# A change to a kernel

A Trainium2 kernel in raw Bass. Each change is traced through the code before it is run; then its result is given, and at the end why.

## The inputs

From the reference program:

~~~python
kernel_name = 'mk_gnn_ffn_d2_gnn_r32_1cc710'
~~~

The reference program's inputs, by name, type and shape:

~~~text
x: float32 [3125, 256]
src: int32 [50000]
dst: int32 [50000]
edge_weight: float32 [50000]
L0_gnn_weight: float32 [256, 256]
L0_gnn_bias: float32 [256]
L0_ffn_W_gat: float32 [256, 16]
L0_ffn_att_src: float32 [4, 4]
L0_ffn_att_dst: float32 [4, 4]
L0_ffn_b_gat: float32 [16]
L0_ffn_ln_gamma: float32 [16]
L0_ffn_ln_beta: float32 [16]
L0_ffn_W1: float32 [4, 256, 512]
L0_ffn_b1: float32 [4, 512]
L0_ffn_W2: float32 [4, 512, 256]
L0_ffn_b2: float32 [4, 256]
L0_ffn_edge_index: int32 [2, 32768]
L1_gnn_W1: float32 [256, 256]
L1_gnn_as1: float32 [4, 64]
L1_gnn_ad1: float32 [4, 64]
L1_gnn_b1: float32 [256]
L1_gnn_W2: float32 [256, 256]
L1_gnn_as2: float32 [4, 64]
L1_gnn_ad2: float32 [4, 64]
L1_gnn_b2: float32 [256]
L1_gnn_WN: float32 [256, 256]
L1_gnn_asN: float32 [4, 64]
L1_gnn_adN: float32 [4, 64]
L1_gnn_bN: float32 [256]
L1_ffn_Wr: float32 [256, 8]
L1_ffn_br: float32 [8]
L1_ffn_W1: float32 [8, 256, 512]
L1_ffn_b1: float32 [8, 512]
L1_ffn_W2: float32 [8, 512, 256]
L1_ffn_b2: float32 [8, 256]
L1_ffn_gamma: float32 [256]
L1_ffn_beta: float32 [256]
~~~

## The kernel

This version passes the check below. Parts that the changes do not touch are left out, as marked.

~~~python
from contextlib import ExitStack
from types import SimpleNamespace
import concourse.bass as bass
from concourse import mybir
P = 128
N = 3125
D = 256
E = 50000
EG = 32768
NT = (N + P - 1) // P
LAST = N - (NT - 1) * P
ET = 4
CH = ET * P
F = 512
COPIES = 8
GN = 5
# ... lines 17 to 30 left out
class Chain:
    def __init__(self, eng, sem):
        self.eng, self.sem, self.n, self.base, self.i, self.per = eng, sem, 0, 0, None, 0
    def enter(self, i, per):
        self.i, self.per, self.base, self.n = i, per, self.base + self.n, 0
    def leave(self, trips):
        assert self.n == self.per, (self.n, self.per)
        self.i, self.base, self.n = None, self.base + self.per * trips, 0
    def next(self, ins):
        ins.then_inc(self.sem, 1)
        self.n += 1
        at = self.base + self.n
        self.eng.wait_ge(self.sem, at if self.i is None else self.i * self.per + at)
def setup(nc, block, m, x_in):
    made, loaded, zeroed, iotas = m.sem("const_made"), m.sem("x_loaded"), m.sem("x_zeroed"), m.sem("iota_made")
    steps = m.sem("setup_steps")
    @block.gpsimd
    def _(pool):
        nc.gpsimd.memset(m.ident[:, :], 0.0).then_inc(made, 1)
        nc.gpsimd.memset(m.before[:, :], 1.0).then_inc(made, 1)
# ... lines 51 to 53 left out
        pool.wait_ge(made, 2)
        nc.gpsimd.affine_select(out=m.ident[:, :], in_=m.ident[:, :], compare_op=ALU.not_equal, fill=1.0, base=0,
                                pattern=[[-1, P]], channel_multiplier=1).then_inc(made, 1)
        nc.gpsimd.affine_select(out=m.before[:, :], in_=m.before[:, :], compare_op=ALU.is_gt, fill=0.0, base=0,
                                pattern=[[1, P]], channel_multiplier=-1).then_inc(made, 1)
        pool.wait_ge(made, 4)
# ... lines 60 to 79 left out
def sort_edges(nc, block, m, name, key_in, val_in, w_in, nch, rec_dram, rec, bucket):
# ... lines 81 to 83 left out
    assert pf * fc == edges and fc % COPIES == 0
    ncol = nch * ET
    dummy = P * ncol
    half = COPIES // 2
    trips = fc // COPIES
    loaded, cleared, rec_filled, passed = (m.sem(f"{name}_{s}") for s in ("loaded", "cleared", "recfilled", "passed"))
    steps, ends, sums, placed, staged, back = (m.sem(f"{name}_{s}") for s in ("steps", "ends", "sums", "placed", "staged", "back"))
    sent = [m.dma_sem(f"{name}_sent{s}") for s in range(2)]
    key, hi, val = m.sort_key[:, 0:fc], m.sort_hi[:, 0:fc], m.sort_val[:, 0:fc]
    w, lo_f, val_f = m.sort_w[:, 0:fc], m.sort_lo_f[:, 0:fc], m.sort_val_f[:, 0:fc]
    lo_i, place, row = m.sort_lo[:, 0:fc], m.sort_place[:, 0:fc], m.sort_row[:, 0:fc]
# ... lines 95 to 98 left out
    total, nchunk, cend, add = small[:, 3, 0:NT], small[:, 4, 0:NT], small[:, 5, 0:NT], small[:, 6, 0:NT]
    total_i = m.sort_small_i[:, :]
    ps_before, ps_total = m.psum[0][:, 0:NT], m.psum[0][:, 64:64 + NT]
    parts = m.work[:, 0:COPIES * 3 * ncol].rearrange("p (k c) -> p k c", k=COPIES)
    @block.sync
    def _(sp):
# ... lines 105 to 107 left out
        if w_in is not None:
            sp.dma_start(w[0:pf, :], w_in.rearrange("(p f) -> p f", f=fc)).then_inc(loaded, 16)
        for k in range(COPIES):
            sp.dma_start(rec_dram[k][0:dummy, :].rearrange("(p c) k -> p (c k)", p=P), m.work[:, 0:3 * ncol]).then_inc(rec_filled, 16)
        for s in range(2):
            sp.wait_ge(sent[s], trips * half * 16)
        for k in range(COPIES):
            sp.dma_start(parts[:, k, :], rec_dram[k][0:dummy, :].rearrange("(p c) k -> p (c k)", p=P)).then_inc(back, 16)
    @block.tensor
    def _(pe):
        pe.wait_ge(ends, 1)
        nc.tensor.matmul(ps_before, m.before[:, :], own, start=True, stop=True)
        nc.tensor.matmul(ps_total, m.ones[:, :], own, start=True, stop=True).then_inc(sums, 1)
    @block.vector
    def _(dve):
        chain = Chain(dve, steps)
        nc.vector.memset(key, NT * P)
        nc.vector.memset(val, 0)
        nc.vector.memset(w, 0.0)
        nc.vector.memset(prev, 0.0)
        nc.vector.memset(m.work[:, 0:3 * ncol], 0.0).then_inc(cleared, 1)
        dve.wait_ge(cleared, 1)
        dve.wait_ge(loaded, 48 if w_in is not None else 32)
        nc.vector.tensor_scalar(lo_i, key, P - 1, None, ALU.bitwise_and)
        chain.next(nc.vector.tensor_scalar(place, key, 7, None, ALU.logical_shift_right))
        chain.next(nc.vector.tensor_copy(hi, place))
        chain.next(nc.vector.tensor_tensor(mask, hi.unsqueeze(1).to_broadcast([P, NT, fc]),
                                           m.iota[:, 0:NT].unsqueeze(2).to_broadcast([P, NT, fc]), ALU.is_equal))
        dve.wait_ge(rec_filled, 16 * COPIES)
        flat = m.work[:, 10000:15000].bitcast(BF16)[:, 0:NT * fc]
        chain.next(nc.vector.tensor_tensor_scan(m.work[:, 0:NT * fc], m.ones[:, 0:1].to_broadcast([P, NT * fc]), flat,
                                                0.0, ALU.mult, ALU.add))
        chain.next(nc.vector.tensor_copy(cum, count[:, :, fc - 1]))
        nc.vector.tensor_copy(prev[:, 1:NT], cum[:, 0:NT - 1]).then_inc(placed, 1)
        dve.wait_ge(placed, 1)
        nc.vector.tensor_tensor(own, cum, prev[:, 0:NT], ALU.subtract).then_inc(ends, 1)
        dve.wait_ge(sums, 1)
        chain.next(nc.vector.tensor_scalar(total, ps_total, float(CH - 1), None, ALU.add))
        chain.next(nc.vector.tensor_copy(total_i, total))
        chain.next(nc.vector.tensor_scalar(total_i, total_i, 9, None, ALU.logical_shift_right))
        chain.next(nc.vector.tensor_copy(nchunk, total_i))
        chain.next(nc.vector.tensor_tensor_scan(cend, m.ones[:, 0:NT], nchunk, 0.0, ALU.mult, ALU.add))
        chain.next(nc.vector.tensor_tensor(add, cend, nchunk, ALU.subtract))
        chain.next(nc.vector.scalar_tensor_tensor(add, add, float(CH), ps_before, ALU.mult, ALU.add))
        chain.next(nc.vector.tensor_tensor(add, add, prev[:, 0:NT], ALU.subtract))
        chain.next(nc.vector.tensor_scalar(add, add, -1.0, None, ALU.add))
        chain.next(nc.vector.tensor_tensor(count, count, add.unsqueeze(2).to_broadcast([P, NT, fc]), ALU.add))
        chain.next(nc.vector.tensor_tensor(count, count, mask, ALU.mult))
        chain.next(nc.vector.tensor_reduce(hi, count.rearrange("p b f -> p f b"), AX.X, ALU.add))
        chain.next(nc.vector.tensor_copy(place, hi))
        nc.vector.tensor_scalar(m.sort_hi2[:, 0:fc], key, float(NT * P), m.dummy[:, 0:1] if nch == NCH else m.dummy[:, 1:2], ALU.is_ge, ALU.mult)
        chain.next(nc.vector.tensor_scalar(row, place, P - 1, None, ALU.bitwise_and))
        chain.next(nc.vector.tensor_scalar(place, place, 7, None, ALU.logical_shift_right))
        chain.next(nc.vector.scalar_tensor_tensor(hi, row, float(ncol), place, ALU.mult, ALU.add))
        chain.next(nc.vector.tensor_tensor(row, hi, m.sort_hi2[:, 0:fc], ALU.add))
        cmp = m.work[:, 0:NT * nch].rearrange("p (c b) -> p c b", b=NT)
        chain.next(nc.vector.tensor_tensor(cmp, cend.unsqueeze(1).to_broadcast([P, nch, NT]),
                                           m.iotac[:, 0:nch].unsqueeze(2).to_broadcast([P, nch, NT]), ALU.is_le))
        chain.next(nc.vector.tensor_reduce(m.sort_hi2[:, 0:nch], cmp, AX.X, ALU.add))
# ... lines 167 to 179 stand in the diff
        chain.next(nc.vector.tensor_copy(m.small[:, 0:1], m.ones[:, 0:1]))
        for k in range(0, COPIES, 4):
            chain.next(nc.vector.tensor_tensor(parts[:, k, :], parts[:, k, :], parts[:, k + 2, :], ALU.add))
        chain.next(nc.vector.tensor_tensor(rec, parts[:, 0, :], parts[:, 4, :], ALU.add))
        low = rec.rearrange("p (c k) -> p c k", k=3)[:, :, 0]
        chain.next(nc.vector.tensor_scalar(low, low, -1.0, None, ALU.add))
    @block.gpsimd
    def _(pool):
        pool.wait_ge(rec_filled, 16 * COPIES)
        with pool.Fori(0, trips) as i:
            for s in range(2):
                pool.wait_ge(staged, i * 2 + s + 1)
                pool.sem_inc(passed, 1)
                for f in range(half):
                    nc.gpsimd.indirect_dma_start(
                        out=rec_dram[s * half + f], out_offset=bass.IndirectOffsetOnAxis(ap=m.stage_row[s][:, f:f + 1], axis=0),
                        in_=m.stage_rec[s][:, f, :], in_offset=None).then_inc(sent[s], 16)
def norm_rows(nc, block, m, name, src, dst, tiles=NT):
    steps, var_ready, std_ready = m.sem(f"{name}_steps"), m.sem(f"{name}_var"), m.sem(f"{name}_std")
    square = m.work[:, 0:tiles * D].rearrange("p (t d) -> p t d", t=tiles)
    mean, var, std = (m.stats[:, k, 0:tiles] for k in range(3))
    def wide(a):
        return a.unsqueeze(2).to_broadcast([P, tiles, D])
    @block.vector
    def _(dve):
        chain = Chain(dve, steps)
        chain.next(nc.vector.tensor_reduce(mean, src, AX.X, ALU.add))
        chain.next(nc.vector.tensor_scalar(mean, mean, 1.0 / D, None, ALU.mult))
        chain.next(nc.vector.tensor_tensor(dst, src, wide(mean), ALU.subtract))
        chain.next(nc.vector.tensor_tensor(square, dst, dst, ALU.mult))
        chain.next(nc.vector.tensor_reduce(var, square, AX.X, ALU.add))
        nc.vector.tensor_scalar(var, var, 1.0 / D, LN_EPS, ALU.mult, ALU.add).then_inc(var_ready, 1)
        dve.wait_ge(std_ready, 1)
        chain.next(nc.vector.reciprocal(std, std))
        chain.next(nc.vector.tensor_tensor(dst, dst, wide(std), ALU.mult))
    @block.scalar
    def _(act):
        act.wait_ge(var_ready, 1)
        nc.scalar.activation(std, var, ACT.Sqrt).then_inc(std_ready, 1)
def project(nc, block, m, name, w_in, width, src, table, att_src=None, att_dst=None, keep_t=None):
    dh = width // HEADS
    rw = width + 2 * HEADS if att_src is not None else width
    staged, turned, turned_sb, done, taken, rows, stored, w_loaded, mult = (
        m.sem(f"{name}_{s}") for s in ("staged", "turned", "turnedsb", "done", "taken", "rows", "stored", "wloaded", "mult"))
    xs, xt = m.slot_x, m.slot_xt
    TB = 3
    ps_t = [m.psum[j % TB][:, 0:2 * P].rearrange("p (k n) -> p k n", k=2) for j in range(GN)]
    ps_h = [m.psum[TB + j][:, 0:width] for j in range(GN)]
    wt = m.w_mat[:, :, 0:width]
    acc = m.acc
    trips = NT // GN
    @block.sync
    def _(sp):
        sp.dma_start(wt, w_in.rearrange("(k p) n -> p k n", p=P)).then_inc(w_loaded, 16)
        if att_src is not None:
            sp.dma_start(m.att[:, 0, 0:width], att_src.rearrange("h c -> (h c)").partition_broadcast(P)).then_inc(w_loaded, 16)
# ... lines 236 to 283 stand in the diff
                heads = acc[:, t, 0:width + HEADS].rearrange("p (h w) -> p h w", h=HEADS)
                prod, sm = m.prod, m.small
                nc.vector.tensor_scalar(heads[:, :, 0:dh], ps_h[j].rearrange("p (h c) -> p h c", h=HEADS), 0.0, None, ALU.add)
# ... lines 287 to 293 stand in the diff
                dve.wait_ge(rows, t + 1)
                chain.next(nc.vector.tensor_tensor(sm[:, 0:HEADS], m.state[:, t, 0:HEADS], acc[:, t, width + HEADS:rw], ALU.add))
                chain.next(nc.vector.scalar_tensor_tensor(m.state[:, t, HEADS:2 * HEADS], sm[:, 0:HEADS], 0.2, sm[:, 0:HEADS],
                                                          ALU.mult, ALU.max))
        chain.leave(trips)
def sum_edges(nc, block, m, name, table, rec, bucket, nch):
    passed, copied, staged, hot, summed, taken, out = (m.sem(f"{name}_{s}") for s in ("passed", "copied", "staged", "hot", "summed", "taken", "out"))
    landed = [m.dma_sem(f"{name}_landed{s}") for s in range(2)]
    rows = [m.rows[s][:, :, 0:D] for s in range(2)]
    ps = [m.psum[s][:, 0:D] for s in range(2)]
    nrec = ET * 3
    @block.vector
    def _(dve):
        def stage(c, s, first):
            nc.vector.tensor_scalar(m.stage[s][:, :, :].rearrange("p t k -> p (t k)"), rec[:, bass.ds(c * nrec, nrec)], 0.0, None, ALU.add).then_inc(copied, 1)
            dve.wait_ge(copied, c + 1)
            nc.vector.tensor_copy(m.stage_idx[s][:, :], m.stage[s][:, :, 1]).then_inc(staged, 1)
            for t in range(ET):
                ins = nc.vector.tensor_scalar(m.hot[s][:, t, :], m.iota[:, :], m.stage[s][:, t, 0:1], m.stage[s][:, t, 2:3],
                                              ALU.is_equal, ALU.mult)
            ins.then_inc(hot, 1)
# ... lines 315 to 322 stand in the diff
            stage(s, s, True)
        with dve.Fori(0, nch // 2 - 1) as i:
            for s in range(2):
                take(i * 2 + s, s)
                stage(i * 2 + (2 + s), s, False)
        for s in range(2):
            take(nch - 2 + s, s)
    @block.gpsimd
    def _(pool):
        with pool.Fori(0, nch // 2) as i:
            for s in range(2):
                pool.wait_ge(staged, i * 2 + s + 1)
                pool.sem_inc(passed, 1)
                for t in range(ET):
                    nc.gpsimd.indirect_dma_start(
                        out=rows[s][:, t, :], out_offset=None, in_=table,
                        in_offset=bass.IndirectOffsetOnAxis(ap=m.stage_idx[s][:, t:t + 1], axis=0)).then_inc(landed[s], 16)
    @block.tensor
    def _(pe):
        with pe.Fori(0, nch // 2) as i:
            for s in range(2):
                pe.wait_ge(hot, i * 2 + s + 1)
                pe.wait_ge(landed[s], i * (16 * ET) + 16 * ET)
                for t in range(ET):
                    ins = nc.tensor.matmul(ps[s], m.hot[s][:, t, :], rows[s][:, t, :], start=t == 0, stop=t == ET - 1)
                ins.then_inc(summed, 1)
def attend_edges(nc, block, m, name, width, table, rec, bucket, nch):
    dh = width // HEADS
    w1 = dh + 1
    hw = HEADS * w1
    rw = hw + HEADS
    nrec = ET * 3
    SL = 3
    s_ = lambda n: m.sem(f"{name}_{n}")
    passed, copied, staged, hot, pen_r, hott, hott_sb, best, best_t, top, spread, score, wexp, shrink, scaled, summed, taken, chain_s = (
        s_(n) for n in ("passed", "copied", "staged", "hot", "pen", "hott", "hottsb", "best", "bestt", "top", "spread", "score", "wexp",
                        "shrink", "scaled", "summed", "taken", "chain"))
    landed = [m.dma_sem(f"{name}_landed{s}") for s in range(SL)]
    rows = [m.rows[s][:, :, 0:rw] for s in range(SL)]
    ps_hott, ps_best, ps_spread = m.psum[0], m.psum[1], m.psum[2]
    ps_sum = [m.psum[3 + s][:, 0:hw] for s in range(2)]
    trips = nch // 6
    @block.gpsimd
    def _(pool):
        with pool.Fori(0, nch // SL) as i:
            for s in range(SL):
                pool.wait_ge(staged, i * SL + s + 1)
                pool.sem_inc(passed, 1)
                for t in range(ET):
                    nc.gpsimd.indirect_dma_start(
                        out=rows[s][:, t, :], out_offset=None, in_=table,
                        in_offset=bass.IndirectOffsetOnAxis(ap=m.stage_idx[s][:, t:t + 1], axis=0)).then_inc(landed[s], 16)
    @block.vector
    def _(dve):
        chain = Chain(dve, chain_s)
        def stage(c, s):
            nc.vector.tensor_scalar(m.stage[s][:, :, :].rearrange("p t k -> p (t k)"), rec[:, bass.ds(c * nrec, nrec)], 0.0, None, ALU.add).then_inc(copied, 1)
            dve.wait_ge(copied, c + 1)
            nc.vector.tensor_copy(m.stage_idx[s][:, :], m.stage[s][:, :, 1]).then_inc(staged, 1)
            nc.vector.tensor_tensor(m.hot[s][:, :, :], m.iota[:, :].unsqueeze(1).to_broadcast([P, ET, P]),
                                    m.stage[s][:, :, 0:1].to_broadcast([P, ET, P]), ALU.is_equal).then_inc(hot, 1)
        def maximum(c, s, i3, z):
# ... lines 385 to 387 left out
            for t in range(ET):
                for h in range(HEADS):
                    a = rows[s][:, t, hw + h:hw + h + 1]
# ... lines 391 to 398 left out
        def load_bucket(c):
            return dve.value_load(bucket[0:1, bass.ds(c, 1)], min_val=0, max_val=NT)
# ... lines 401 to 412 left out
        def scores(c, s, z):
# ... lines 414 to 417 left out
            chain.next(nc.vector.tensor_tensor(v, rows[s][:, :, hw:rw], sp[:, :, 0:4], ALU.add))
# ... lines 419 to 421 left out
        def scale(c, s, z):
            dve.wait_ge(wexp, c + 1)
            nc.vector.tensor_tensor(
                m.msg[z][:, 0:ET * hw].rearrange("p (t h w) -> p t h w", t=ET, h=HEADS),
                rows[s][:, :, 0:hw].rearrange("p t (h w) -> p t h w", h=HEADS),
                m.wexp[z][:, :].rearrange("p (t h) -> p t h", t=ET).unsqueeze(3).to_broadcast([P, ET, HEADS, w1]),
                ALU.mult).then_inc(scaled, 1)
        def take(b, c, z):
# ... lines 430 to 434 left out
            nc.vector.tensor_tensor(acc, acc, ps_sum[z], ALU.add).then_inc(taken, 1)
            dve.wait_ge(taken, c + 1)
        def body(c, k, i3, first=False, last2=False, last=False):
# ... lines 438 to 446 left out
            if not (last or last2):
                stage(c + 2, (s + 2) % 3)
# ... lines 449 to 451 left out
        stage(0, 0)
        stage(1, 1)
# ... lines 454 to 456 left out
        per = 3 + 5 + 3 + 1
        with dve.Fori(0, trips - 2) as i:
            chain.enter(i, 6 * per)
            for k in range(6):
                body(i * 6 + (6 + k), k, i * 2 + (2 + k // 3))
        chain.leave(trips - 2)
# ... lines 463 to 467 left out
    def _(act):
# ... lines 469 to 484 left out
        with act.Fori(0, trips - 2) as i:
# ... lines 486 to 494 left out
    def _(pe):
# ... lines 496 to 513 left out
        def sums(c, s, z):
            pe.wait_ge(scaled, c + 1)
            if not isinstance(c, int) or c >= 2:
                pe.wait_ge(taken, c + (-1))
# ... lines 518 to 533 left out
        with pe.Fori(0, trips - 2) as i:
# ... lines 535 to 576 left out
def gate_nodes(nc, block, m, name, b_in, gamma_in, beta_in):
# ... lines 578 to 580 left out
    at = [0]
    def take(*shape):
# ... lines 583 to 585 left out
        v = m.work[:, at[0]:at[0] + n]
        at[0] += n
# ... lines 588 to 591 left out
    sc = take(NT * NE).rearrange("p (t e) -> p t e", t=NT)
    rank = take(NT * NE).rearrange("p (t e) -> p t e", t=NT)
    gt = take(NT * NE * NE).rearrange("p (t i j) -> p t i j", t=NT, i=NE)
    eq = take(NT * NE * NE).rearrange("p (t i j) -> p t i j", t=NT, i=NE)
    def wide(a, w=W):
        return a.unsqueeze(2).to_broadcast([P, NT, w])
    def par(k):
        return m.bias[:, k * W:(k + 1) * W].unsqueeze(1).to_broadcast([P, NT, W])
    @block.sync
    def _(sp):
        for k, a in enumerate((b_in, gamma_in, beta_in)):
            sp.dma_start(m.bias[:, k * W:(k + 1) * W], a.partition_broadcast(P)).then_inc(loaded, 16)
    @block.vector
    def _(dve):
        chain = Chain(dve, steps)
        attended(nc, m, chain, W, agg)
        dve.wait_ge(loaded, 48)
        chain.next(nc.vector.tensor_tensor(agg, agg, par(0), ALU.add))
        chain.next(nc.vector.tensor_reduce(mean, agg, AX.X, ALU.add))
        chain.next(nc.vector.tensor_scalar(mean, mean, 1.0 / W, None, ALU.mult))
        chain.next(nc.vector.tensor_tensor(agg, agg, wide(mean), ALU.subtract))
        chain.next(nc.vector.tensor_tensor(sq, agg, agg, ALU.mult))
        chain.next(nc.vector.tensor_reduce(var, sq, AX.X, ALU.add))
        nc.vector.tensor_scalar(var, var, 1.0 / W, LN_EPS, ALU.mult, ALU.add).then_inc(var_ready, 1)
        dve.wait_ge(std_ready, 1)
        chain.next(nc.vector.reciprocal(std, std))
        chain.next(nc.vector.tensor_tensor(agg, agg, wide(std), ALU.mult))
        chain.next(nc.vector.tensor_tensor(agg, agg, par(1), ALU.mult))
        chain.next(nc.vector.tensor_tensor(agg, agg, par(2), ALU.add))
        chain.next(nc.vector.tensor_reduce(sc, agg.rearrange("p t (h e) -> p t e h", h=HEADS), AX.X, ALU.add))
        chain.next(nc.vector.tensor_scalar(sc, sc, 1.0 / HEADS, None, ALU.mult))
        rank_of(nc, m, chain, sc, gt, eq, rank, NE, NT)
        chain.next(nc.vector.tensor_reduce(top, sc, AX.X, ALU.max))
        nc.vector.tensor_tensor(sc, sc, wide(top, NE), ALU.subtract).then_inc(to_exp, 1)
        chain.next(nc.vector.tensor_scalar(rank, rank, 2.0, None, ALU.is_lt))
        dve.wait_ge(exped, 1)
        chain.next(nc.vector.tensor_tensor(sc, sc, rank, ALU.mult))
        chain.next(nc.vector.tensor_reduce(tot, sc, AX.X, ALU.add))
        chain.next(nc.vector.reciprocal(tot, tot))
        chain.next(nc.vector.tensor_tensor(m.gates[:, :, :].rearrange("p e t -> p t e"), sc, wide(tot, NE), ALU.mult))
    @block.scalar
    def _(act):
        act.wait_ge(var_ready, 1)
        nc.scalar.activation(std, var, ACT.Sqrt).then_inc(std_ready, 1)
        act.wait_ge(to_exp, 1)
        nc.scalar.activation(sc, sc, ACT.Exp).then_inc(exped, 1)
def rank_of(nc, m, chain, sc, gt, eq, rank, ne, nt):
    at_j = sc.unsqueeze(2).to_broadcast([P, nt, ne, ne])
    at_i = sc.unsqueeze(3).to_broadcast([P, nt, ne, ne])
    chain.next(nc.vector.tensor_tensor(gt, at_j, at_i, ALU.is_gt))
    chain.next(nc.vector.tensor_tensor(eq, at_j, at_i, ALU.is_equal))
    chain.next(nc.vector.tensor_tensor(eq, eq, m.lower[:, 0:ne, 0:ne].unsqueeze(1).to_broadcast([P, nt, ne, ne]), ALU.mult))
    chain.next(nc.vector.tensor_tensor(gt, gt, eq, ALU.add))
    chain.next(nc.vector.tensor_reduce(rank, gt, AX.X, ALU.add))
def turn_rows(nc, block, m, name):
    staged, turned, out = m.sem(f"{name}_staged"), m.sem(f"{name}_turned"), m.sem(f"{name}_out")
# ... lines 648 to 666 stand in the diff
def route(nc, block, m, name, wr_in, br_in, w1_in, b1_in, w2_in, b2_in):
    NE = 8
    capacity = float(-(-int(N * 1.25) // NE))
    assert capacity == 489.0
    loaded, steps, summed, mean_in, logits_in, e1, e1d, e2, e2d, e3, e3d, index, wide_in = (
        m.sem(f"{name}_{s}") for s in ("loaded", "steps", "summed", "mean", "logits", "e1", "e1d", "e2", "e2d", "e3", "e3d",
                                       "index", "wide"))
    got = m.dma_sem(f"{name}_got")
    work = m.work
    colsum = work[:, 12000:12000 + D]
    mu = work[:, 12256:12258]
    muw = work[:, 12300:12300 + 2 * P].rearrange("p (k n) -> p k n", k=2)
    wr = work[:, 12600:12600 + 2 * NE].rearrange("p (k e) -> p k e", k=2)
    br = work[:, 12620:12620 + NE]
    rw, ex, scl = work[:, 12640:12648], work[:, 12650:12658], work[:, 12660:12668]
    top, tot = work[:, 12670:12671], work[:, 12671:12672]
    gt = work[:, 12700:12764].rearrange("p (t i j) -> p t i j", t=1, i=NE)
    eq = work[:, 12764:12828].rearrange("p (t i j) -> p t i j", t=1, i=NE)
    rank = work[:, 12830:12838]
    sel, val, num = work[:, 12840:12848], work[:, 12850:12852], work[:, 12852:12854]
    diff = work[:, 12854:12855]
    ps_mean, ps_logit = m.psum[6][:, 0:2], m.psum[7][:, 0:NE]
    offs = work[:, 12860:12874]
    offs_i = m.expert_rows
    @block.sync
    def _(sp):
        sp.dma_start(wr, wr_in.rearrange("(k p) e -> p k e", p=P)).then_inc(loaded, 16)
        sp.dma_start(br, br_in.partition_broadcast(P)).then_inc(loaded, 16)
    @block.tensor
    def _(pe):
        pe.wait_ge(summed, 1)
        for k in range(2):
            nc.tensor.matmul(ps_mean[:, k:k + 1], colsum[:, k * P:(k + 1) * P], m.ones[:, 0:1], start=True, stop=False)
            ins = nc.tensor.matmul(ps_mean[:, k:k + 1], m.xn[0:LAST, NT - 1, k * P:(k + 1) * P], m.ones[0:LAST, 0:1], start=False, stop=True)
        ins.then_inc(mean_in, 1)
        pe.wait_ge(wide_in, 1)
        pe.wait_ge(loaded, 32)
        for k in range(2):
            ins = nc.tensor.matmul(ps_logit, muw[:, k, :], wr[:, k, :], start=k == 0, stop=k == 1)
        ins.then_inc(logits_in, 1)
    @block.vector
    def _(dve):
        chain = Chain(dve, steps)
        nc.vector.tensor_reduce(colsum, m.xn[:, 0:NT - 1, :].rearrange("p t d -> p d t"), AX.X, ALU.add).then_inc(summed, 1)
        dve.wait_ge(mean_in, 1)
        chain.next(nc.vector.tensor_scalar(mu, ps_mean, 1.0 / N, None, ALU.mult))
        nc.vector.tensor_copy(muw, mu.unsqueeze(2).to_broadcast([P, 2, P])).then_inc(wide_in, 1)
        dve.wait_ge(logits_in, 1)
        chain.next(nc.vector.tensor_tensor(rw, ps_logit, br, ALU.add))
        for n, (ready, done) in enumerate(((e1, e1d), (e2, e2d))):
            chain.next(nc.vector.tensor_reduce(top, rw, AX.X, ALU.max))
            nc.vector.tensor_scalar(rw, rw, top, None, ALU.subtract).then_inc(ready, 1)
            dve.wait_ge(done, 1)
            chain.next(nc.vector.tensor_reduce(tot, ex, AX.X, ALU.add))
            chain.next(nc.vector.reciprocal(tot, tot))
            chain.next(nc.vector.tensor_scalar(rw, ex, tot, None, ALU.mult))
# ... lines 723 to 728 left out
        for k in range(2):
            chain.next(nc.vector.tensor_scalar(sel, rank, float(k), None, ALU.is_equal))
            chain.next(nc.vector.tensor_tensor(ex, sel, rw, ALU.mult))
            chain.next(nc.vector.tensor_reduce(val[:, k:k + 1], ex, AX.X, ALU.add))
            chain.next(nc.vector.tensor_tensor(ex, sel, m.iota[:, 0:NE], ALU.mult))
            chain.next(nc.vector.tensor_reduce(num[:, k:k + 1], ex, AX.X, ALU.add))
        nc.vector.tensor_tensor(diff, val[:, 1:2], val[:, 0:1], ALU.subtract).then_inc(e3, 1)
        dve.wait_ge(e3d, 1)
        chain.next(nc.vector.tensor_scalar(tot, diff, 1.0, None, ALU.add))
        chain.next(nc.vector.reciprocal(tot, tot))
        chain.next(nc.vector.tensor_copy(m.gates[:, 0, :], tot.to_broadcast([P, NT])))
        chain.next(nc.vector.tensor_tensor(tot, tot, diff, ALU.mult))
        chain.next(nc.vector.tensor_copy(m.gates[:, 1, :], tot.to_broadcast([P, NT])))
        for k in range(2):
            for c in range(2):
                chain.next(nc.vector.tensor_scalar(offs[:, 7 * k + c:7 * k + c + 1], num[:, k:k + 1], float(D), float(c * P), ALU.mult, ALU.add))
            for c in range(4):
                chain.next(nc.vector.tensor_scalar(offs[:, 7 * k + 2 + c:7 * k + 3 + c], num[:, k:k + 1], float(F), float(c * P), ALU.mult, ALU.add))
            chain.next(nc.vector.tensor_tensor(offs[:, 7 * k:7 * k + 6], offs[:, 7 * k:7 * k + 6], m.pid[:, 0:1].to_broadcast([P, 6]), ALU.add))
            chain.next(nc.vector.tensor_copy(offs[:, 7 * k + 6:7 * k + 7], num[:, k:k + 1]))
        nc.vector.tensor_copy(offs_i[:, :], offs).then_inc(index, 1)
    @block.scalar
    def _(act):
        for ready, done in ((e1, e1d), (e2, e2d)):
            act.wait_ge(ready, 1)
            nc.scalar.activation(ex, rw, ACT.Exp).then_inc(done, 1)
        act.wait_ge(e3, 1)
        nc.scalar.activation(diff, diff, ACT.Exp).then_inc(e3d, 1)
    @block.gpsimd
    def _(pool):
        def gather(out, table, col):
            nc.gpsimd.indirect_dma_start(out=out, out_offset=None, in_=table,
                                         in_offset=bass.IndirectOffsetOnAxis(ap=offs_i[:, col:col + 1], axis=0)).then_inc(got, 16)
        pool.wait_ge(index, 1)
        for k in range(2):
            for c in range(2):
                gather(m.w1[k][:, c, :], w1_in.rearrange("e d f -> (e d) f"), 7 * k + c)
            for c in range(4):
                gather(m.w2[k][:, c, :], w2_in.rearrange("e f d -> (e f) d"), 7 * k + 2 + c)
                gather(m.b1[k][:, c:c + 1], b1_in.rearrange("e (f o) -> (e f) o", o=1), 7 * k + 2 + c)
            gather(m.b2[k][:, :], b2_in, 7 * k + 6)
        pool.wait_ge(got, 2 * 11 * 16)
def experts(nc, block, m, name, ne, out, params=None):
    loaded = [m.sem(f"{name}_loaded{s}") for s in range(2)]
    hidden, gelud, made, added = (m.sem(f"{name}_{s}") for s in ("hidden", "gelud", "made", "added"))
    half = GN * P // 2
    ps_h = [m.psum_all[:, 2 * b:2 * b + 2, 0:half] for b in range(2)]
    ps_y = [m.psum[4 + j % 4][:, 0:D] for j in range(GN)]
    trips = NT // GN
    KF = F // P
    ht = m.work[:, 0:KF * GN * P].rearrange("p (k n) -> p k n", k=KF)
    @block.sync
    def _(sp):
        if params is not None:
            w1_in, b1_in, w2_in, b2_in = params
# ... lines 784 to 790 stand in the diff
                    sp.dma_start(m.b1[s][:, :], b1_in[e].rearrange("(k p) -> p k", p=P)).then_inc(loaded[s], 16)
# ... lines 792 to 797 stand in the diff
                pe.wait_ge(loaded[s], 64 * (e // 2 + 1))
# ... lines 799 to 839 stand in the diff
    loaded, steps, made, stored = m.sem("fin_loaded"), m.sem("fin_steps"), m.sem("fin_made"), m.sem("fin_stored")
    @block.sync
    def _(sp):
        sp.dma_start(m.bias[:, :], gamma_in.partition_broadcast(P)).then_inc(loaded, 16)
        sp.dma_start(m.prod[:, 0, :], beta_in.partition_broadcast(P)).then_inc(loaded, 16)
        sp.wait_ge(made, 1)
        sp.dma_start(y_out[0:(NT - 1) * P, :].rearrange("(t p) d -> p t d", p=P), m.xn[:, 0:NT - 1, :]).then_inc(stored, 16)
        sp.dma_start(y_out[(NT - 1) * P:N, :], m.xn[0:LAST, NT - 1, :]).then_inc(stored, 16)
        sp.wait_ge(stored, 32)
    @block.vector
    def _(dve):
        chain = Chain(dve, steps)
        dve.wait_ge(loaded, 32)
        chain.next(nc.vector.tensor_tensor(m.x[:, :, :], m.x[:, :, :], m.prod[:, 0, :].unsqueeze(1).to_broadcast([P, NT, D]), ALU.add))
        chain.next(nc.vector.tensor_tensor(m.xn[:, :, :], m.xn[:, :, :], m.bias[:, :].unsqueeze(1).to_broadcast([P, NT, D]), ALU.mult))
        nc.vector.tensor_tensor(m.xn[:, :, :], m.xn[:, :, :], m.x[:, :, :], ALU.add).then_inc(made, 1)
def memory(nc, ctx):
    m = SimpleNamespace(turn=0, semaphores=None)
    def sb(name, shape, dt=F32):
        return ctx.enter_context(nc.sbuf_tensor(name, shape, dt))
    m.dma_sem = lambda name: ctx.enter_context(nc.semaphore(name))
    m.x = sb("x", [P, NT, D])
    m.xn = sb("xn", [P, NT, D])
    m.xt = sb("xt", [P, 2, NT * P])
    m.hidden = m.xt[:, :, :].rearrange("p k n -> p (k n)").rearrange("p (t d) -> p t d", t=NT)
    m.acc = sb("acc", [P, NT + 1, D + 2 * HEADS])
    m.state = sb("state", [P, NT + 1, 2 * HEADS])
    m.den = sb("den", [P, NT, HEADS])
    m.work = sb("work", [P, 15000])
    m.rec = [sb(f"rec{k}", [P, n * ET * 3]) for k, n in enumerate((NCH, NCHG, NCH))]
    m.bucket = [sb(f"bucket{k}", [P, n], I32) for k, n in enumerate((NCH, NCHG, NCH))]
    flat = m.xt[:, :, :].rearrange("p k n -> p (k n)")
    cols = [flat[:, 400 * k:400 * (k + 1)] for k in range(10)]
    m.sort_key, m.sort_val, m.sort_lo, m.sort_place, m.sort_row = (c.bitcast(I32) for c in cols[0:5])
    m.sort_hi, m.sort_w, m.sort_hi2, m.sort_lo_f, m.sort_val_f = cols[5:10]
    m.sort_small = flat[:, 4000:4000 + 8 * 32].rearrange("p (k n) -> p k n", k=8)
    m.sort_small_i = flat[:, 4300:4300 + NT].bitcast(I32)
    m.stage_rec = [sb(f"stage_rec{s}", [P, COPIES // 2, 3]) for s in range(2)]
    m.stage_row = [sb(f"stage_row{s}", [P, COPIES // 2], I32) for s in range(2)]
    m.ident, m.before, m.ones, m.iota = (sb(n, [P, P]) for n in ("ident", "before", "ones", "iota"))
    m.iota_i = m.work[:, 0:P].bitcast(I32)
    m.iota_c = m.work[:, P:P + NCH].bitcast(I32)
    m.pid_i = m.work[:, 300:302].bitcast(I32)
    m.iotac, m.pid, m.dummy, m.lower = sb("iotac", [P, NCH]), sb("pid", [P, 2]), sb("dummy_rows", [P, 2]), sb("lower", [P, 8, 8])
    m.stats = sb("stats", [P, 3, NT])
    m.bias, m.prod, m.att = sb("bias", [P, D]), sb("prod", [P, 2, D]), sb("att", [P, 2, D])
    m.small, m.idle = sb("small", [P, 16]), sb("idle", [P, 1])
    m.gates = sb("gates", [P, 4, NT])
    m.expert_rows = sb("expert_rows", [P, 14], I32)
    m.slot_x = [m.work[:, 256 * j:256 * (j + 1)] for j in range(GN)]
    m.slot_xt = [m.work[:, 1280 + 256 * j:1280 + 256 * (j + 1)].rearrange("p (k n) -> p k n", k=2) for j in range(GN)]
    m.w_mat = m.work[:, 2560:3072].rearrange("p (k n) -> p k n", k=2)
    at = [0]
    def view(*shape):
        n = 1
        for d in shape:
            n *= d
        v = m.work[:, at[0]:at[0] + n]
        at[0] += n
# ... lines 899 to 902 left out
    m.rows = [view(ET, RW) for _ in range(3)]
# ... lines 904 to 908 left out
    m.stage = [view(ET, 3) for _ in range(3)]
# ... lines 910 to 915 left out
    assert at[0] <= 15000
    at[0] = 4 * GN * P
# ... lines 918 to 921 left out
    assert at[0] <= 12000
    m.psum_all = ctx.enter_context(nc.psum_tensor("psum", [P, 8, 512], F32))
    m.psum = [m.psum_all[:, k, :] for k in range(8)]
    return m
SEMAPHORES = 40
class Stage:
    def __init__(self, nc, m):
        self.nc, self.m = nc, m
        if m.semaphores is None:
            m.semaphores = max(nc.free_semaphores) + 1 - 2 * SEMAPHORES
    def __enter__(self):
# ... lines 933 to 936 left out
        m.sem = lambda name: self.ctx.enter_context(nc.semaphore(name, num=next(numbers)))
# ... lines 938 to 947 left out
def program(nc, a, y_out):
    with ExitStack() as ctx:
# ... lines 950 to 953 left out
        sorted_dram = [[nc.dram_tensor(f"sorted{k}_{c}", [P * ET * n + P, 3], F32).ap() for c in range(COPIES)]
                       for k, n in enumerate((NCH, NCHG, NCH))]
# ... lines 956 to 961 left out
        for k, (key, val, w, nch) in enumerate(graphs):
# ... lines 963 to 984 left out
        for k, (w, att_src, att_dst, b) in enumerate(layers):
            with Stage(nc, m) as block:
                project(nc, block, m, f"l{k}p", a["L1_gnn_" + w], D, m.xn if k == 0 else hidden, table_att,
                        a["L1_gnn_" + att_src], a["L1_gnn_" + att_dst])
# ... lines 989 to 1023 left out
~~~

## The check

Each version is built for the chip and then run in the instruction-level simulator with its race detector on. The run must end, and the outputs must be finite and agree with the reference within bounds. A version can fail by a data race, a semaphore race, a deadlock, NaN or inf, wrong values, a read of memory that it has not written, or a refusal by the build. The simulator fills memory that was never written with NaN and refuses most reads of bytes that still belong to an earlier tile.

## Change 1, to the kernel above

~~~diff
--- before.py
+++ after.py
@@ -167,13 +167,16 @@
         chain.next(nc.vector.tensor_copy(bucket[:, 0:nch], m.sort_hi2[:, 0:nch]))
         chain.next(nc.vector.tensor_scalar(lo_f, lo_i, 1.0, None, ALU.add))
         chain.next(nc.vector.tensor_copy(val_f, val))
-        with dve.Fori(0, trips) as i:
+        def stage(at, s):
+            for q, column in enumerate((lo_f, val_f, w)):
+                nc.vector.tensor_scalar(m.stage_rec[s][:, :, q], column[:, bass.ds(at, half)], 0.0, None, ALU.add)
+            nc.vector.tensor_scalar(m.stage_row[s][:, :], row[:, bass.ds(at, half)], 0.0, None, ALU.add).then_inc(staged, 1)
+        for s in range(2):
+            stage(half * s, s)
+        with dve.Fori(1, trips) as i:
             for s in range(2):
                 dve.wait_ge(sent[s], i * (half * 16))
-                at = i * COPIES + half * s
-                for q, column in enumerate((lo_f, val_f, w)):
-                    nc.vector.tensor_scalar(m.stage_rec[s][:, :, q], column[:, bass.ds(at, half)], 0.0, None, ALU.add)
-                nc.vector.tensor_scalar(m.stage_row[s][:, :], row[:, bass.ds(at, half)], 0.0, None, ALU.add).then_inc(staged, 1)
+                stage(i * COPIES + half * s, s)
         dve.wait_ge(back, 16 * COPIES)
         for k in range(0, COPIES, 2):
             nc.vector.tensor_tensor(parts[:, k, :], parts[:, k, :], parts[:, k + 1, :], ALU.add)
@@ -236,48 +239,52 @@
             sp.dma_start(m.att[:, 1, 0:width], att_dst.rearrange("h c -> (h c)").partition_broadcast(P)).then_inc(w_loaded, 16)
         with sp.Fori(0, trips) as i:
             for j in range(GN):
-                sp.wait_ge(taken if att_src is None else rows, i * GN + j + 1)
+                sp.wait_ge(taken if att_src is None else rows, i * GN + j + (2 if att_src is None else 1))
                 sp.dma_start(table[bass.ds(i * (GN * P) + j * P, P), 0:rw], acc[:, i * GN + j, 0:rw]).then_inc(stored, 16)
         sp.wait_ge(stored, 16 * NT)
     @block.scalar
     def _(act):
+        act.sem_inc(turned_sb, 1)
         with act.Fori(0, trips) as i:
             for j in range(GN):
-                act.wait_ge(turned, i * GN)
+                act.wait_ge(turned, i * GN + 1)
                 nc.scalar.copy(xs[j][:, :], src[:, i * GN + j, :]).then_inc(staged, 1)
             for j in range(GN):
-                act.wait_ge(turned, i * GN + j + 1)
-                act.wait_ge(done, i * GN)
+                act.wait_ge(turned, i * GN + j + 2)
+                act.wait_ge(done, i * GN + 1)
                 nc.scalar.copy(xt[j][:, :, :], ps_t[j]).then_inc(turned_sb, 1)
                 if keep_t is not None:
                     nc.scalar.copy(keep_t[:, :, bass.ds(i * (GN * P) + j * P, P)], ps_t[j]).then_inc(turned_sb, 1)
     per = 2 if keep_t is not None else 1
     @block.tensor
     def _(pe):
+        pe.sem_inc(turned, 1)
+        pe.sem_inc(done, 1)
         with pe.Fori(0, trips) as i:
             for j in range(GN):
                 pe.wait_ge(staged, i * GN + j + 1)
-                pe.wait_ge(turned_sb, i * (GN * per) + max(0, j - TB + 1) * per)
+                pe.wait_ge(turned_sb, i * (GN * per) + (max(0, j - TB + 1) * per + 1))
                 for k in range(2):
                     ins = nc.tensor.transpose(ps_t[j][:, k, :], xs[j][:, k * P:(k + 1) * P], m.ident[:, :])
                 ins.then_inc(turned, 1)
             for j in range(GN):
-                pe.wait_ge(turned_sb, i * (GN * per) + (j + 1) * per)
+                pe.wait_ge(turned_sb, i * (GN * per) + ((j + 1) * per + 1))
                 pe.wait_ge(w_loaded, 16 if att_src is None else 48)
-                pe.wait_ge(taken, i * GN)
+                pe.wait_ge(taken, i * GN + 1)
                 for k in range(2):
                     ins = nc.tensor.matmul(ps_h[j], xt[j][:, k, :], wt[:, k, :], start=k == 0, stop=k == 1)
                 ins.then_inc(done, 1)
     @block.vector
     def _(dve):
         chain = Chain(dve, mult)
+        dve.sem_inc(taken, 1)
         if att_src is not None:
             dve.wait_ge(w_loaded, 48)
         with dve.Fori(0, trips) as i:
             chain.enter(i, 0 if att_src is None else 2 * GN)
             for j in range(GN):
                 t = i * GN + j
-                dve.wait_ge(done, i * GN + j + 1)
+                dve.wait_ge(done, i * GN + j + 2)
                 if att_src is None:
                     nc.vector.tensor_scalar(acc[:, t, 0:width], ps_h[j], 0.0, None, ALU.add).then_inc(taken, 1)
                     continue
@@ -287,7 +294,7 @@
                 nc.vector.tensor_scalar(heads[:, :, dh], m.ones[:, 0:HEADS], 1.0, None, ALU.mult)
                 nc.vector.tensor_tensor(prod[:, 1, 0:width], ps_h[j], m.att[:, 1, 0:width], ALU.mult)
                 nc.vector.tensor_tensor(prod[:, 0, 0:width], ps_h[j], m.att[:, 0, 0:width], ALU.mult).then_inc(taken, 1)
-                dve.wait_ge(taken, t + 1)
+                dve.wait_ge(taken, t + 2)
                 nc.vector.tensor_reduce(m.state[:, t, 0:HEADS], prod[:, 1, 0:width].rearrange("p (h c) -> p h c", h=HEADS), AX.X, ALU.add)
                 nc.vector.tensor_reduce(acc[:, t, width + HEADS:rw], prod[:, 0, 0:width].rearrange("p (h c) -> p h c", h=HEADS),
                                         AX.X, ALU.add).then_inc(rows, 1)
@@ -315,8 +322,9 @@
         def take(c, s):
             b = dve.value_load(bucket[0:1, bass.ds(c, 1)], min_val=0, max_val=NT)
             dve.wait_ge(summed, c + 1)
-            dve.wait_ge(taken, c)
+            dve.wait_ge(taken, c + 1)
             nc.vector.tensor_tensor(m.acc[:, b, 0:D], m.acc[:, b, 0:D], ps[s], ALU.add).then_inc(taken, 1)
+        dve.sem_inc(taken, 1)
         nc.vector.memset(m.acc[:, :, :], 0.0).then_inc(out, 1)
         dve.wait_ge(out, 1)
         for s in range(2):
@@ -648,19 +656,21 @@
     ps_t = [m.psum[j][:, 0:2 * P].rearrange("p (k n) -> p k n", k=2) for j in range(GN)]
     @block.scalar
     def _(act):
+        act.sem_inc(out, 1)
         with act.Fori(0, NT // GN) as i:
             for j in range(GN):
-                act.wait_ge(turned, i * GN)
+                act.wait_ge(turned, i * GN + 1)
                 nc.scalar.copy(m.slot_x[j][:, :], m.xn[:, i * GN + j, :]).then_inc(staged, 1)
             for j in range(GN):
-                act.wait_ge(turned, i * GN + j + 1)
+                act.wait_ge(turned, i * GN + j + 2)
                 nc.scalar.copy(m.xt[:, :, bass.ds(i * (GN * P) + j * P, P)], ps_t[j]).then_inc(out, 1)
     @block.tensor
     def _(pe):
+        pe.sem_inc(turned, 1)
         with pe.Fori(0, NT // GN) as i:
             for j in range(GN):
                 pe.wait_ge(staged, i * GN + j + 1)
-                pe.wait_ge(out, i * GN)
+                pe.wait_ge(out, i * GN + 1)
                 for k in range(2):
                     ins = nc.tensor.transpose(ps_t[j][:, k, :], m.slot_x[j][:, k * P:(k + 1) * P], m.ident[:, :])
                 ins.then_inc(turned, 1)
@@ -784,7 +794,7 @@
             for e in range(ne):
                 s = e % 2
                 if e >= 2:
-                    sp.wait_ge(made, NT * (e - 1))
+                    sp.wait_ge(made, NT * (e - 1) + 1)
                 sp.dma_start(m.w1[s][:, :, :], w1_in[e].rearrange("(k p) f -> p k f", p=P)).then_inc(loaded[s], 16)
                 sp.dma_start(m.w2[s][:, :, :], w2_in[e].rearrange("(k p) d -> p k d", p=P)).then_inc(loaded[s], 16)
                 with nc.allow_non_contiguous_dma(reason="512 biases to the partitions of their features"):
@@ -792,6 +802,7 @@
                 sp.dma_start(m.b2[s][0:1, :], b2_in[e:e + 1, :]).then_inc(loaded[s], 16)
     @block.tensor
     def _(pe):
+        pe.sem_inc(made, 1)
         for e in range(ne):
             s = e % 2
             if params is not None:
@@ -799,41 +810,42 @@
             w1, w2, b2 = m.w1[s], m.w2[s], m.b2[s]
             with pe.Fori(0, trips) as i:
                 for f in range(KF):
-                    pe.wait_ge(gelud, i * KF + (e * trips * KF + f))
+                    pe.wait_ge(gelud, i * KF + (e * trips * KF + f + 1))
                     for k in range(2):
                         for hf in range(2):
                             ins = nc.tensor.matmul(ps_h[f % 2][:, hf, :], w1[:, k, f * P:(f + 1) * P],
                                                    m.xt[:, k, bass.ds(i * (GN * P) + hf * half, half)], start=k == 0, stop=k == 1)
                     ins.then_inc(hidden, 1)
-                pe.wait_ge(gelud, i * KF + (e * trips * KF + KF + 1))
-                pe.wait_ge(added, i * GN + e * NT)
+                pe.wait_ge(gelud, i * KF + (e * trips * KF + KF + 2))
+                pe.wait_ge(added, i * GN + (e * NT + 1))
                 for j in range(GN):
                     if j >= 4:
-                        pe.wait_ge(added, i * GN + (e * NT + j - 3))
+                        pe.wait_ge(added, i * GN + (e * NT + j - 2))
                     for k in range(KF):
                         nc.tensor.matmul(ps_y[j], ht[:, k, j * P:(j + 1) * P], w2[:, k, :], start=k == 0, stop=False)
                     nc.tensor.matmul(ps_y[j], m.ones[0:1, :], b2[0:1, :], start=False, stop=True).then_inc(made, 1)
     @block.scalar
     def _(act):
-        act.sem_inc(gelud, 1)
+        act.sem_inc(gelud, 2)
         for e in range(ne):
             if params is not None:
                 act.wait_ge(loaded[e % 2], 64 * (e // 2 + 1))
             with act.Fori(0, trips) as i:
                 for f in range(KF):
                     act.wait_ge(hidden, i * KF + (e * trips * KF + f + 1))
-                    act.wait_ge(made, i * GN + e * NT)
+                    act.wait_ge(made, i * GN + (e * NT + 1))
                     nc.scalar.activation(ht[:, f, :].rearrange("p (a n) -> p a n", a=2), ps_h[f % 2], ACT.Gelu,
                                          bias=m.b1[e % 2][:, f:f + 1]).then_inc(gelud, 1)
     @block.vector
     def _(dve):
+        dve.sem_inc(added, 1)
         for e in range(ne):
             with dve.Fori(0, trips) as i:
                 for j in range(GN):
                     t = i * GN + j
-                    dve.wait_ge(made, i * GN + (e * NT + j + 1))
+                    dve.wait_ge(made, i * GN + (e * NT + j + 2))
                     if e:
-                        dve.wait_ge(added, i * GN + (e * NT + j - NT + 1))
+                        dve.wait_ge(added, i * GN + (e * NT + j - NT + 2))
                     nc.vector.scalar_tensor_tensor(out[:, t, :], ps_y[j], m.gates[:, e, bass.ds(t, 1)], out[:, t, :],
                                                    ALU.mult, ALU.add).then_inc(added, 1)
 def finish(nc, block, m, gamma_in, beta_in, y_out):
~~~

### Trace

1. The hunks, in order.
 - `sort_edges`, DVE: the first trip is peeled into a local `stage(at, s)`, and the loop becomes `Fori(1, trips)`. It touches `stage_rec`, `stage_row`, `sent`, `staged`.
 - `project`: one `sem_inc` each on `turned_sb` (Activation), `turned` and `done` (PE), `taken` (DVE), with the waits on these raised by one. It touches `xs`, `xt`, `ps_t` (banks 0-2), `ps_h` (banks 3-7), `acc`. A second hunk there changes `t + 1` to `t + 2`.
 - `sum_edges`: `taken` starts at 1 and its wait becomes `c + 1`.
 - `turn_rows`: `out` and `turned` start at 1, waits raised.
 - `experts`: `made` and `added` start at 1, `gelud` at 2 instead of 1, waits raised on SP, PE, Activation and DVE. It touches `ps_h` (banks 0-3), `ps_y` (banks 4-7), `ht`, `out` and the weights.

2. `sort_edges` slots. Does the peel keep every column once? Peeled: `stage(0, 0)` takes columns 0-3 and `stage(4, 1)` columns 4-7. Loop i=1: at = 8 and 12. The last trip i = trips-1 ends at column trips*8 = fc. For 50000 edges with fc = 400, trips = 50 and the last `at` values are 392 and 396. Nothing is missed or repeated.

3. `sort_edges` counts. Each `stage` increments `staged` once: after the peel the value is 2, and after trip i it is 2i+2. Pool waits `i * 2 + s + 1`: trip 0 wants 1 and 2, trip 1 wants 3 and 4, trip 49 wants 99 and 100. The total is 100. For slot reuse, trip 1 waits `sent[s] >= 64`, which is four indirect DMAs of 16, all of pool trip 0 on that slot. Could pool trip 1 contribute part of those 64? It needs `staged` 3 (slot 0), which comes only after this wait. So 64 means that all four have landed. The last trip waits 49*64, and SP waits trips*64 = 50*64.

4. `sort_edges` operands before the first read. `lo_f` and `val_f` are written through `chain.next`, which waits for each. `row` was also finished by `chain.next`, and `w` comes after `loaded` and the memset ordered by `cleared`. The removed wait at trip 0 was for value 0 and ordered nothing. The helper's four instructions are the former four, with a constant offset in the peel, and both addresses are ordinary free-dimension slices.

5. `project`, transposes. `turned` = 1 after `pe.sem_inc`, then 1 + 5i + j + 1 after transpose pair j. Activation waits `i * GN + 1` before overwriting `xs[j]`: trip 0 wants 1, trip 1 wants 6 (all five turned), trip 4 wants 21. Its second wait `i * GN + j + 2` is exactly pair j. PE's reuse of a `ps_t` bank: j=3 shares bank 0 with j=0 and wants `per + 1` in trip 0, which is the seed plus all `per` copies of j=0. j=4 wants `2*per + 1`, the copies of j=1. Trip 1 j=0 wants `5*per + 1`, all copies of trip 0. The banks are drained before each rewrite.

6. Is there a start-up circle? PE's first wait is on `staged` 1, from Activation, which wants `turned` 1. That seed is issued by PE ahead of its loop. PE then wants `turned_sb` 1, seeded by Activation ahead of its loop. Each seed precedes every wait on its own queue, so all can be posted.

7. `project`, matmuls. PE waits `turned_sb >= i*5*per + (j+1)*per + 1`, the seed plus the copies of j. It waits `taken >= 5i + 1`: trip 1 wants 6, all five `ps_h` reads. `done` is 1 + 5i + j + 1 after matmul j, DVE waits `i * GN + j + 2`, and Activation waits `5i + 1` before overwriting `xt`. Trip 4, j=4: `done` 26 = 25 + 1. Everything agrees.

8. `project`, DVE and SP. With attention, DVE increments `taken` once per tile, so after tile t it is t+2, and `dve.wait_ge(taken, t + 2)` therefore still waits for the `prod[:, 0]` write. A leftover `t + 1` would have left the two reduces unordered after the product writes, but the line is changed. SP chooses between `taken` with +2 and `rows` with +1. `rows` has no seed, and the DVE wait `rows, t + 1` is rightly untouched. For `att_src is None`, tile 0 wants `taken` 2, its actual write.

9. `sum_edges`. Seed 1; take c waits `c + 1` and then raises it to c+2. c=0 wants 1, c=1 wants 2, c=nch-1 wants nch. The read-modify-write of `m.acc` stays serialised with the preceding take. The printed PE and Pool queues wait on `hot`, `landed`, `staged`, not on `taken`. `out` in this function is unseeded and keeps its wait of 1.

10. `turn_rows`. `out` is 1 + copies, PE wants `5i + 1`. `turned` is 1 + pairs, Activation wants `5i + 1` and `5i + j + 2`. Trip 0 wants 1 and 2..6, the final trip 21 and 22..26. PE waits for all five copies before reusing any bank. The `staged` waits carry no seed on either side.

11. `experts`, `gelud`. Seed 2. Hidden f goes to pair f%2 and needs gelu f-2. The wait is G + f + 1 with G = earlier gelus: f=0 wants 1, f=1 wants 2 (both met by the seed), f=2 wants 3 (gelu 0), f=3 wants 4 (gelu 1). Trip 1, f=0 wants 5: gelus 0, 1, 2 done, and gelu 2 was the last user of pair 0. f=1 wants 6, gelu 3. The output matmuls want KF + 2 = 6, all four. The jump of two is issued as one increment, ahead of any gelu on the same queue.

12. `experts`, `made` and `added`. Activation overwrites `ht` after `made >= 5i + e*NT + 1`, all output matmuls so far. DVE tile j wants +j+2. PE wants `added` 5i + e*NT + 1, and for j=4, which reuses bank 4, the term is j-2 = 2: seed plus tile 0. For e=1, tile 0, DVE wants `added` 2, the first expert's tile 0 update. SP at e=2 wants `made` NT + 1 = 26, all of expert 0's outputs, before overwriting slot 0 weights.

13. Can a seed and an engine increment trade places? A sequencer instruction does not wait for preceding engine work, per the Trainium skill's "PSUM — Partial Sum Buffer". Here the seed is the earlier one and signals no data, so nothing is claimed early. Each seeded semaphore is raised by one queue only. The clearing of semaphores in `Stage` is in lines left out; `gelud` already took a queue-leading `sem_inc` in the passing kernel, so the same kind of instruction meets that code.

14. Weighing. Every seed is matched by one more on each printed wait, including the self-waits and the SP waits. No data access moved relative to its ordering. The riskiest access is the peeled write of `stage_rec` against slot reuse in trip 1, closed by `dve.wait_ge(sent[s], i * (half * 16))` at 64. Residual risk lies in `sem_inc` by 2 and in the unprinted clears. The forecast is a pass.

Verdict before the run: it passes the check (chance of passing: 93 in 100).

### Result

The version passed the check.

## Why change 1 passed

A near version read memory that it had not written, or went out of bounds:

~~~text
RuntimeError: Attempt to read data for psum tensor psum (id: 1) accessed memory that's uninitialized
~~~

From that version to this one:

~~~diff
--- before.py
+++ after.py
@@ -285,5 +285,5 @@
             for j in range(GN):
                 t = i * GN + j
-                dve.wait_ge(done, i * GN + j + 1)
+                dve.wait_ge(done, i * GN + j + 2)
                 if att_src is None:
                     nc.vector.tensor_scalar(acc[:, t, 0:width], ps_h[j], 0.0, None, ALU.add).then_inc(taken, 1)
~~~

The change seeds `done` with `pe.sem_inc(done, 1)` before any matmul, so every wait on it must ask for one more. The easiest place to break is the DVE side of `project`. In tile 0, `dve.wait_ge(done, i * GN + j + 2)` asks for 2: the seed plus the first `ins.then_inc(done, 1)`. Only then is `ps_h[0]`, PSUM bank 3, read. In trip 4, j = 4 it asks for 26, the seed plus 25 matmul groups.

The near version differs only there, with `+ 1`. Its first wait is met by the seed, so DVE may read `ps_h[0]` with no matmul behind it. That fits the message about uninitialized data in tensor `psum`. The message names neither the instruction nor the bank, so tile 0 is likely, not shown.

The printed earlier PSUM matmul writes, in `sort_edges`, go to bank 0. The other seeded counters follow the same arithmetic: `turned` to `+ 2`, `taken` to `t + 2`, `gelud` to `+ f + 1` on a seed of 2.

The deciding rule comes from the code: a wait that guards data must ask for at least the seed plus the count of producing increments that it needs. The reading of unwritten memory as a failure comes from the message.

On a chip. No chip run of this version is shown, and a pass in the simulator leaves that open.

The trace in hindsight. Step 7 decided it: `done` is 1 + 5i + j + 1 after matmul j and DVE waits `i * GN + j + 2`; trip 4, j = 4 gives 26, recounted right. Steps 3, 5, 8, 9, 10, 11 and 12 recount correctly as well. Step 2's fc = 400 for 50000 edges rests on left-out lines, though `pf * fc == edges` allows it with pf = 125. Step 13 left the clears in `Stage` open, and step 14 the `sem_inc` by 2; the result settles both for the simulator only. Step 14 ranked the peeled `stage_rec` write as riskiest, while the near version broke at the `done` wait that step 7 had closed.

To carry over. When a semaphore gets a starting increment, list every wait on it across all queues and check that each one that guards data asks for the seed plus the producing increments that it needs, since one left at the old value is met one increment early, and at the `done` wait here before any data exists.
